# A change to a kernel

A Trainium2 kernel in raw Bass. Each change is traced through the code before it is run; then its result is given, and at the end why.

## The inputs

From the reference program:

~~~python
kernel_name = 'mk_seq_preln_d1_jaxref_r8_daf3a8'
~~~

The reference program's inputs, by name, type and shape:

~~~text
L0_attn_x: float32 [1, 2048, 256]
L0_attn_global_tokens: float32 [1, 16, 256]
L0_attn_ln_scale: float32 [256]
L0_attn_ln_bias: float32 [256]
L0_attn_Wq: float32 [256, 256]
L0_attn_Wk: float32 [256, 256]
L0_attn_Wv: float32 [256, 256]
L0_attn_Wo: float32 [256, 256]
L0_ffn_gate_w: float32 [64, 256]
L0_ffn_w_gate: float32 [64, 176, 256]
L0_ffn_w_up: float32 [64, 176, 256]
L0_ffn_w_down: float32 [64, 256, 176]
L0_ffn_sh_gate: float32 [352, 256]
L0_ffn_sh_up: float32 [352, 256]
L0_ffn_sh_down: float32 [256, 352]
~~~

## The kernel

This version passes the check below. Parts that the changes do not touch are left out, as marked.

~~~python
from contextlib import ExitStack
from itertools import groupby
import concourse.bass as bass
from concourse import mybir
F32 = mybir.dt.float32
BF16 = mybir.dt.bfloat16
I32 = mybir.dt.int32
U32 = mybir.dt.uint32
ALU = mybir.AluOpType
ACT = mybir.ActivationFunctionType
AX = mybir.AxisListType
P = 128
T, D = 2048, 256
NT = T // P
DC = D // P
H, HD, G, WIN = 16, 16, 16, 32
BLK = 64
NB = P // BLK
WK = WIN + BLK
NK = WK + G
RG = 4
NJ = H // RG
HV = HD + 1
EX, TOPK, F, FS = 64, 6, 176, 352
CAP = 2 * ((T * TOPK + EX - 1) // EX)
MAIN = 256
TPE = CAP // P
FT = F - P
W1C = 2 * P + 64 + FT
META = D
ROW = 272
ZW = 2176
ZN = EX * P * ROW // (P * ZW)
LN_EPS = 1e-5
SM_SCALE = float(HD) ** -0.5
NEG = -1e30
BIG = 1 << 15
UN = 4
YS = 6
LAST_C = 53
FC = 3
NL = 2
NTL = 4
NPAIR = (NT - NL - NTL) // 2
NTP = NTL // 2
NQ = NT // 4
WARM = (10, 3, 2)
PIECES = ((0, 1), (1, 3), (4, 4), (8, 4), (12, 4))
NORMED = (0, 1, NQ, 2 * NQ)
BY_DVE = range(2, 6)
FSP = FC * P
AHEAD = 12
FIXED = UN
LEVELS = ((1, 128), (2, 124), (2, 120), (1, 116), (1, 112), (8, 108), (8, 104), (7, 100), (8, 96), (7, 92),
          (2, 88), (7, 84), (3, 80), (2, 76), (1, 72))
BY_RANK = [P] * FIXED + [h for n, h in LEVELS for _ in range(n)]
RUNS = ((0, 20), (44, EX), (20, 44))
RANKS = [r for first, end in RUNS for r in range(first, end)]
HALF = [BY_RANK[r] for r in RANKS]
KEY = 1 << 18
WSLOT = 2 * W1C + 2 * D
class Step:
    def __init__(self, off, i=None, coef=0):
        self.off, self.i, self.coef = off, i, coef
    def __add__(self, n):
        return Step(self.off + n, self.i, self.coef)
    def __sub__(self, n):
        return self + -n
    def times(self, per, n=0):
        const = per * self.off + n
        return const if self.i is None else self.i * (per * self.coef) + const
    def turn(self, per, n=0, ring=UN):
        const = per * (self.off // ring) + n
        return const if self.i is None else self.i * (per * self.coef // ring) + const
    @property
    def slot(self):
        return self.off % UN
    @property
    def odd(self):
        return self.off % 2
    def first(self, n=1):
        return self.i is None and self.off < n
def build(nc, x, glob, ln_s, ln_b, wq, wk, wv, wo, gate, w1, w2, shg, shu, shd, out):
    rows = nc.dram_tensor("expert_rows", (EX * CAP, ROW), F32, kind="Internal").ap()
    acc_b = nc.dram_tensor("acc_b", (T, D), F32, kind="Internal").ap()
    acc_c = nc.dram_tensor("acc_c", (T, D), F32, kind="Internal").ap()
    with ExitStack() as ctx:
        def sb(name, shape, dt=F32):
            return ctx.enter_context(nc.sbuf_tensor(name, shape, dt))
        def sem(name):
            return ctx.enter_context(nc.semaphore(name))
        def sem2(name, n=2):
            return [sem(f"{name}{j}") for j in range(n)]
        PS = ctx.enter_context(nc.psum_tensor("PS", [P, 8, 512], F32))
        passed = sem("passed")
        def hold(e, sm, value):
            e.wait_ge(sm, value)
            if not isinstance(value, int):
                e.sem_inc(passed, 1)
# ... lines 100 to 113 left out
        XN = sb("XN", [P, 2, D])
# ... lines 115 to 130 left out
        QT = sb("QT", [P, 2, DC, NB, 2, BLK])
        KW = sb("KW", [P, 2, DC, NB, NK])
        VS = sb("VS", [P, UN, H, HV])
        VW = sb("VW", [P, UN, NB, H, HV])
        SMX = sb("SMX", [P, NT * D])
        SM = SMX[:, 0:2 * H * NK].rearrange("p (t h k) -> p t h k", t=2, h=H)
        XA = SMX[:, :].rearrange("p (t d) -> p t d", t=NT)
        smax = sb("smax", [P, 2, H])
        PT = sb("PT", [P, RG, NJ, P])
        rden = sb("rden", [P, H])
        AO = sb("AO", [P, 2, D])
        AOT = sb("AOT", [P, 2, DC, P])
        X1 = sb("X1", [P, NT, D])
        XR = sb("XR", [P, UN, ROW])
# ... lines 145 to 157 left out
        M = sb("M", [P, 2, EX], BF16)
# ... lines 159 to 164 left out
        tie = sb("tie", [EX, EX])
        room = sb("room", [1, EX])
        rank_at = sb("rank_at", [EX, EX])
        count_e = sb("count_e", [EX, 1])
# ... lines 169 to 180 left out
        TH = sb("TH", [P, FC, P])
        SG1 = sb("SG1", [P, FC, P])
        SH = sb("SH", [P, FC, P])
# ... lines 184 to 188 left out
        XG = sb("XG", [P, UN, 2, ROW])
        XET = sb("XET", [P, 2, DC, MAIN])
# ... lines 191 to 194 left out
        SL = sb("SL", [P, 2, 2, MAIN])
        HE = PT[:, :, :, :].rearrange("p g j q -> p (g j q)").rearrange("p (u t n) -> p u t n", u=UN, t=2)
        YE = sb("YE", [P, YS, 2, D])
        zero = sb("zero", [P, ZW])
        XB = sb("XB", [P, NT, D])
# ... lines 200 to 202 left out
        def w1_home(j):
            if j < UN:
                return W1[:, j]
            flat, k = lent[j - UN]
            return flat[:, k * WSLOT:k * WSLOT + 2 * W1C].rearrange("p (c n) -> p c n", c=DC)
        def w2_home(j):
            if j < UN:
                return W2[:, j]
            flat, k = lent[j - UN]
            return flat[:, k * WSLOT + 2 * W1C:(k + 1) * WSLOT].rearrange("p (t d) -> p t d", t=2)
# ... lines 213 to 261 left out
        silu_ready, h_ready = sem("silu_ready"), sem("h_ready")
        dn_done, y_ready = sem("dn_done"), sem("y_ready")
        y_stored = sem2("y_stored", YS)
        b_closed, out_closed = sem("b_closed"), sem("out_closed")
        c_back, b_back, out_back = sem("c_back"), sem2("b_back", 4), sem2("out_back", 4)
# ... lines 267 to 288 left out
        LB, LP, LC, LD, LE, LF = 1, 2, 3, 4, 5, 6
        def steps(step):
            for j in range(max(LP + NT + NPAIR + 1, NT + LF)):
                step(j)
        def normed(b):
            return sum(first <= b for first in NORMED)
        def live(b):
            return 0 <= b < NT
        def early(b):
            return 0 <= b < NL
        def pair_halves():
            yield 0, slice(0, 2)
            yield 1, slice(2, FC)
        def pair_ps(first, h):
            n = (2 - h) * 2 * P
            return PS[:, first + h, 0:n].rearrange("p (f t) -> p f t", t=2 * P)
        def pair_home(p):
            return (SG2, 6) if p in (NPAIR - 1, NPAIR + 1) else (SH2, 7)
        def vw_all(b):
            return 48 * (b // UN + 1) - (16 if b % UN == 0 else 0)
# ... lines 309 to 320 left out
        def rest_in_flight(engine, step):
            with engine.Fori(0, EX // AHEAD) as i:
                for j in range(AHEAD):
                    step(Step(EX + j, i, AHEAD))
            for p in range(EX + EX // AHEAD * AHEAD, 2 * EX):
                step(Step(p))
        def has(e, end):
            return e.i is not None or 0 <= e.off < end
        def even_half(e):
            return P
        def graded_half(e):
            return HALF[e.off]
        def moved(half):
            return (half + 15) // 16 * 16
        def home(e):
            return e.off % AHEAD
        def target(e):
            return e.off % 3 if e.i is not None or e.off <= LAST_C else e.off % 2
        def same_target(e):
            if e.i is None and e.off > LAST_C:
                n = 1
                while target(e - n) != target(e):
                    n += 1
                return e - n
            return e - 3
        def y_home(e):
            return e.off % YS
        def y_uses(j, end=EX):
            return (end - 1 - j) // YS + 1
        def adds_before(e, nt):
            return e.turn(32, 0, YS) if nt == 2 else e.turn(16, 16 * y_uses(y_home(e)), YS)
        def sums_before(e, nt):
            return e.times(2) if nt == 2 else e.times(1, EX)
        def tokens(v, b, n):
            return v[b * P:(b + n) * P, :].rearrange("(t p) d -> p t d", p=P)
        TAIL = (4, 7)
        NE = 3
        ctx.enter_context(nc.allow_low_precision(reason="whole numbers up to 16"))
        block = ctx.enter_context(nc.Block())
        def zero_piece(engine, t, k):
            dst = rows.rearrange("(e t p) r -> t e (p r)", t=TPE, p=P)[t].rearrange("e (h w) -> e h w", h=2)
            return engine.dma_start(dst[:, :, k * ZW:(k + 1) * ZW], zero[:, :])
        @block.sync
        def _(sp):
            def piece(q):
                t, n = PIECES[q]
                sp.dma_start(X1[:, t:t + n, :], x[t * P:(t + n) * P, :].rearrange("(t p) d -> p t d", p=P))\
                  .then_inc(x_loaded[q], 16)
            piece(0)
            sp.dma_start(lns[:, 0, :], ln_s).then_inc(ln_loaded, 16)
            sp.dma_start(lns[:, 1, :], ln_b).then_inc(ln_loaded, 16)
            for q in range(1, len(PIECES)):
                piece(q)
            chunk = "(c p) n -> p c n"
            for dst, src in ((wo_s, wo), (gate_s, gate)):
                sp.dma_start(dst[:, :, :], src.rearrange(chunk, p=P)).then_inc(wog_loaded, 16)
            sp.dma_start(shg_s[:, :, 0:FS], shg.rearrange(chunk, p=P)).then_inc(sh_loaded, 16)
            sp.dma_start(shu_s[:, :, 0:FS], shu.rearrange(chunk, p=P)).then_inc(sh_loaded, 16)
            sp.dma_start(shd_s[:, 0:2, :], shd[0:2 * P, :].rearrange(chunk, p=P)).then_inc(sh_loaded, 16)
            sp.dma_start(shd_s[0:FS - 2 * P, 2, :], shd[2 * P:FS, :]).then_inc(sh_loaded, 16)
            def weights(e, j):
                sp.dma_start(W1S[j], w1[bass.ds(e, 1)].rearrange("e p c n -> p (e c) n")).then_inc(ew_loaded[j], 16)
                sp.dma_start(W2S[j][:, 0, :], w2[bass.ds(e, 1), 0:P].rearrange("e p n -> p (e n)")).then_inc(ew_loaded[j], 16)
                sp.dma_start(W2S[j][0:FT, 1, :], w2[bass.ds(e, 1), P:F].rearrange("e p n -> p (e n)"))\
                  .then_inc(ew_loaded[j], 16)
            slots = rows.rearrange("(e s) r -> e s r", e=EX)
            def expert_rows(e, j, first, nt, half=P):
                h = moved(half)
                sp.dma_start(XG[0:h, j, 0:nt, :],
                             slots[bass.ds(e, 1), first:first + nt * h, :].rearrange("e (p t) r -> p (e t) r", t=nt))\
                  .then_inc(xg_loaded[j], 16)
            def expert(p):
                return sp.value_load(ids[0:1, bass.ds(p, 1)], min_val=0, max_val=EX - 1)
            def step(s):
                a = s
                if live(a):
                    sp.wait_ge(v_evac, a + 1)
                    if a >= UN:
                        sp.wait_ge(pv_done, RG * (a - UN + 1))
                    v = a % UN
                    sp.dma_start(VW[WIN:WK, v, 0], VS[0:BLK, a % UN]).then_inc(vw_loaded[v], 16)
                    sp.dma_start(VW[0:WK, v, 1], VS[BLK - WIN:P, a % UN]).then_inc(vw_loaded[v], 16)
                    if a > 0:
                        sp.dma_start(VW[0:WIN, v, 0], VS[P - WIN:P, (a - 1) % UN]).then_inc(vw_loaded[v], 16)
                if s == LF + 2:
                    for j in range(UN):
                        weights(j, j)
                if s == 2 * LF:
                    for t in range(TPE):
                        sp.wait_ge(tile_zeroed[t], 16 * ZN)
                    sp.wait_ge(sums_ready, 16 * 3)
            steps(step)
            sp.wait_ge(pt_done, RG * NT)
            sp.wait_ge(pv_done, RG * NT)
            sp.wait_ge(order_ready, 1)
            sp.wait_ge(routed, 1)
            for j in range(UN):
                expert_rows(j, j, 0, 2)
            for j in range(FIXED, AHEAD - 2):
                weights(expert(j), j)
            full = sp.value_load(crowded[0:1, 0:1], min_val=0, max_val=T)
            with sp.If(full < 1):
                for p in range(EX - UN):
                    sp.wait_ge(et_done, p + 1)
                    sp.wait_ge(idx_ready, p + 1)
                    n = p + UN
                    expert_rows(expert(n), n % UN, 0, 2, HALF[n])
                    if p < 2:
                        weights(expert(AHEAD - 2 + p), AHEAD - 2 + p)
                    elif p - 2 + AHEAD < EX:
                        sp.wait_ge(dn_done, p - 1)
                        weights(expert(p - 2 + AHEAD), (p - 2) % AHEAD)
            with sp.Else():
                for p in range(2):
                    sp.wait_ge(et_done, p + 1)
                    sp.wait_ge(idx_ready, p + 1)
                    expert_rows(expert(p + UN), p % UN, 0, 2)
                    weights(expert(AHEAD - 2 + p), AHEAD - 2 + p)
                with sp.Fori(0, EX // AHEAD - 1) as i:
                    for j in range(AHEAD):
                        hold(sp, et_done, i * AHEAD + (j + 3))
                        hold(sp, idx_ready, i * AHEAD + (j + 3))
                        expert_rows(expert(i * AHEAD + (j + 2 + UN)), (j + 2) % UN, 0, 2)
                        hold(sp, dn_done, i * AHEAD + (j + 1))
                        weights(expert(i * AHEAD + (j + AHEAD)), j)
                for p in range(EX - EX % AHEAD - AHEAD + 2, EX - UN):
                    sp.wait_ge(et_done, p + 1)
                    sp.wait_ge(idx_ready, p + 1)
                    expert_rows(expert(p + UN), p % UN, 0, 2)
                    if p - 2 + AHEAD < EX:
                        sp.wait_ge(dn_done, p - 1)
                        weights(expert(p - 2 + AHEAD), (p - 2) % AHEAD)
                def rest(p, j):
                    hold(sp, idx_ready, p + (EX - UN + 1))
                    hold(sp, dn_done, p + (EX - UN + 1))
                    e = expert(p)
                    expert_rows(e, j % UN, MAIN, 1)
                    weights(e, j % AHEAD)
                with sp.Fori(0, EX // AHEAD) as i:
                    for j in range(AHEAD):
                        rest(i * AHEAD + j, EX + j)
                for p in range(EX - EX % AHEAD, EX):
                    rest(p, EX + p)
                sp.wait_ge(order_ready, 1)
            last = Step(LAST_C)
            sp.wait_ge(y_stored[y_home(last)], last.turn(32, 32, YS))
            sp.wait_ge(dn_done, LAST_C + 2)
            sp.dma_start(XB[:, :, :], tokens(acc_c, 0, NT)).then_inc(c_back, 16)
            sp.wait_ge(b_closed, 1)
            for k in range(4):
                sp.dma_start(XA[:, k * NQ:(k + 1) * NQ, :], tokens(acc_b, k * NQ, NQ)).then_inc(b_back[k], 16)
            sp.wait_ge(out_closed, 1)
            sp.wait_ge(summed, 4)
            for k in range(4):
                sp.dma_start(XB[:, k * NQ:(k + 1) * NQ, :], tokens(out, k * NQ, NQ)).then_inc(out_back[k], 16)
            for k in range(4):
                sp.wait_ge(summed, 9 + k)
                sp.dma_start(tokens(out, k * NQ, NQ), X1[:, k * NQ:(k + 1) * NQ, :]).then_inc(out_stored, 16)
            sp.wait_ge(out_stored, 16 * 4)
        @block.tensor
        def _(pe):
            def warm(n):
                for _ in range(n):
                    pe.matmul(PS[0:WK, 5, 0:P], ident[:, 0:WK], ident[:, :], start=True, stop=True)
            pe.wait_ge(ident_ready, 1)
            warm(WARM[0])
            def global_keys():
                pe.wait_ge(gkv_loaded, 16 * 3)
                for c in range(DC):
                    for d in range(DC):
                        mm = pe.matmul(PS[:, 0, c * G:(c + 1) * G], wk_s[:, d, c * P:(c + 1) * P], gT[:, d, :],
                                       start=(d == 0), stop=(d == DC - 1))
                mm.then_inc(glob_done, 1)
            def global_values():
                for d in range(DC):
                    mm = pe.matmul(PS[WK:NK, 5, 0:D], gT[:, d, :], wv_s[:, d, :], start=(d == 0), stop=(d == DC - 1),
                                   tile_position=(0, WK))
                mm.then_inc(glob_done, 1)
            def queries_keys(a, e1):
                if a > 0:
                    pe.wait_ge(qk_evac, a)
                else:
                    pe.wait_ge(wq_loaded, 16)
                pe.wait_ge(xt_evac, a + 1)
                if early(e1):
                    pe.wait_ge(sg_ready, e1 + 1)
                for ps, w in ((Q_ps, wq_s), (K_ps, wk_s)):
                    for k in range(DC):
                        for m in range(DC):
                            mm = pe.matmul(ps[:, k, :], w[:, m, k * P:(k + 1) * P], xnT[:, a % 2, m, :],
                                           start=(m == 0), stop=(m == DC - 1))
                mm.then_inc(qk_done, 1)
            def step(s):
                a, b1, b2, c, d1, d2, e1, e2 = (s - k for k in (0, LB, LP, LC, LD, LE, LE, LF))
                if live(b1):
                    pe.wait_ge(qk_evac, b1 + 1)
                    if b1 == 0:
                        pe.wait_ge(glob_evac, 1)
                    else:
                        pe.wait_ge(s_read, RG * b1)
                    if b1 > 1:
                        pe.wait_ge(pt_evac, RG * (b1 - 1))
                    for half in range(2):
                        for k in range(DC):
                            for w in range(NB):
                                for g in (2 * half, 2 * half + 1):
                                    r = slice(32 * g, 32 * g + 32)
                                    mm = pe.matmul(S_ps[:, g, NB * k + w, :],
                                                   QT[r, b1 % 2, k, w].rearrange("p e q -> p (e q)"),
                                                   KW[r, b1 % 2, k, w, :], start=True, stop=True)
                        mm.then_inc(s_done, 1)
                if live(d1):
                    pe.wait_ge(x2_ready, d1 + 1)
                    if d1 > 0:
                        pe.wait_ge(gexp_ready, d1)
                        pe.wait_ge(topi_ready, d1)
                    if d1 > 1:
                        pe.wait_ge(pos_read, d1 - 1)
                    for k in range(DC):
                        mm = pe.transpose(X2T_ps[:, k, :], XR[:, d1 % UN, k * P:(k + 1) * P], ident[:, :])
                    mm.then_inc(x2t_done, 1)
                if live(a):
                    if a in BY_DVE:
                        pe.wait_ge(xn_by_dve, a - BY_DVE.start + 1)
                    else:
                        pe.wait_ge(xn_ready, a + 1 - (len(BY_DVE) if a >= BY_DVE.stop else 0))
                    if c >= 0:
                        pe.wait_ge(ao_ready, c + 1)
                    if a == 0:
                        pe.wait_ge(ident_ready, 1)
                    else:
                        pe.wait_ge(xt_evac, a)
                    for k in range(DC):
                        mm = pe.transpose(XT_ps[:, k, :], XN[:, a % 2, k * P:(k + 1) * P], ident[:, :])
                    mm.then_inc(xt_done, 1)
                    if a == 0:
                        global_keys()
                    elif a < LP:
                        warm(WARM[1])
                    if a < LP:
                        queries_keys(a, e1)
                if live(c):
                    pe.wait_ge(ao_ready, c + 1)
                    for k in range(DC):
                        mm = pe.transpose(AOT_ps[:, k, :], AO[:, c % 2, k * P:(k + 1) * P], ident[:, :])
                    mm.then_inc(aot_done, 1)
                if early(e2):
                    pe.wait_ge(sh_mul, e2 + 1)
                    for f in range(FC):
                        mm = pe.matmul(down_ps, SH[:, f, :], shd_s[:, f, :], start=(f == 0), stop=(f == FC - 1))
                    mm.then_inc(shd_done, 1)
                if early(e1):
                    pe.wait_ge(qk_evac, min(a, NT))
                    if e1 > 0:
                        pe.wait_ge(sg_ready, e1)
# ... lines 576 to 582 left out
                def transposes(n):
                    pe.wait_ge(exp_ready, RG * b2 + n + 1)
                    if live(b1):
                        pe.wait_ge(s_read, RG * b1 + n + 1)
                    if b2 > 0:
                        pe.wait_ge(pt_evac, RG * (b2 - 1) + n + 1)
                    for k in range(NJ):
                        mm = pe.transpose(PT_ps[:, n, k, :], SM[:, b2 % 2, NJ * n + k, :], ident[:, :])
                    mm.then_inc(pt_done, 1)
# ... lines 592 to 674 left out
            def pair_up(p, halves):
                b = NL + 2 * p
                if p > 0:
                    pe.wait_ge(sh2_ready, 2 * p)
                for h, fs in halves:
                    for f in range(fs.start, fs.stop):
                        for k in range(DC):
                            mm = pe.matmul(pair_ps(2, h)[:, f - fs.start, :], shu_s[:, k, f * P:(f + 1) * P],
                                           X2T[:, b:b + 2, k, :], start=(k == 0), stop=(k == DC - 1))
                    mm.then_inc(u2_done, 1)
# ... lines 685 to 698 left out
            B = NT - 1
            def placed(d2):
                pe.wait_ge(m_ready, d2 + 1)
                pe.wait_ge(macc_ready, d2)
                pe.wait_ge(pos_read, d2)
                pe.wait_ge(x1_ready, min(d2 + 2, NT))
                pe.matmul(last_pos_ps, tri[:, :], M[:, d2 % 2, :], start=True, stop=False)
                pe.matmul(last_pos_ps, ones[:, :], Macc[:, :], start=False, stop=True).then_inc(pos_done, 1)
            def rows_turned(d1):
                pe.wait_ge(x2_ready, d1 + 1)
                pe.wait_ge(gexp_ready, d1)
                pe.wait_ge(topi_ready, d1)
                pe.wait_ge(pos_read, B - 3)
                for k in range(DC):
                    mm = pe.transpose(X2T_ps[:, k, :], XR[:, d1 % UN, k * P:(k + 1) * P], ident[:, :])
                mm.then_inc(x2t_done, 1)
            def scored(d1):
                pe.wait_ge(x2t_evac, d1 + 1)
                for k in range(DC):
                    mm = pe.matmul(gate_ps, X2T[:, d1, k, :], gate_s[:, k, :], start=(k == 0), stop=(k == DC - 1))
                mm.then_inc(gate_done, 1)
            def attended_turned(c):
                pe.wait_ge(ao_ready, c + 1)
                for k in range(DC):
                    mm = pe.transpose(AOT_ps[:, k, :], AO[:, c % 2, k * P:(k + 1) * P], ident[:, :])
                mm.then_inc(aot_done, 1)
            def projected(c):
                pe.wait_ge(aot_evac, c + 1)
                pe.wait_ge(x1_ready, c)
                pe.wait_ge(pos_read, c - 1)
                for k in range(DC):
                    mm = pe.matmul(WO_ps, AOT[:, c % 2, k, :], wo_s[:, k, :], start=(k == 0), stop=(k == DC - 1))
                mm.then_inc(vo_done, 1)
            def turned(n):
                pe.wait_ge(exp_ready, RG * B + n + 1)
                pe.wait_ge(pt_evac, RG * (B - 1) + n + 1)
                for k in range(NJ):
                    mm = pe.transpose(PT_ps[:, n, k, :], SM[:, B % 2, NJ * n + k, :], ident[:, :])
                mm.then_inc(pt_done, 1)
# ... lines 738 to 797 left out
            def experts(nt, end, half):
                def rows_t(e):
                    h = half(e)
                    pe.wait_ge(xg_loaded[e.slot], e.turn(16, 16))
                    if not e.first(2):
                        pe.wait_ge(et_evac, e.times(1, -1))
                    for t in range(nt):
                        for d in range(DC):
                            mm = pe.transpose(PS[:, e.odd, d * MAIN + t * h:d * MAIN + (t + 1) * h],
                                              XG[0:h, e.slot, t, d * P:(d + 1) * P], ident[0:h, 0:h])
                    mm.then_inc(et_done, 1)
# ... lines 809 to 823 left out
                def down_head(e, opens):
                    j, h = home(e), half(e)
                    c = slice(e.odd * D, (e.odd + 1) * D)
                    for t in range(nt):
                        pe.matmul(PS[0:h, 5 + t, c], HE[:, e.slot, 0, t * h:(t + 1) * h], W2S[j][:, 0, :],
                                  start=opens, stop=False)
                def down_tail(e, closes):
                    j, h = home(e), half(e)
                    c = slice(e.odd * D, (e.odd + 1) * D)
                    for t in range(nt):
                        r = slice(64 * t, 64 * t + FT)
                        mm = pe.matmul(PS[0:h, 5 + t, c], HE[r, e.slot, 1, t * h:(t + 1) * h], W2S[j][r, 1, :],
                                       start=False, stop=closes)
                    mm.then_inc(dn_done, 1)
                def down(e):
                    pe.wait_ge(h_ready, e.times(2, 2))
                    pe.wait_ge(y_ready, sums_before(e, nt))
                    down_head(e, True)
                    down_tail(e, True)
                def down_two(e):
                    pe.wait_ge(h_ready, e.times(2, 4))
                    pe.wait_ge(w2_doubled, e.times(1, 2))
                    if not e.first():
                        pe.wait_ge(y_ready, sums_before(e, nt))
                    down_head(e, True)
                    down_head(e + 1, False)
                    down_tail(e, False)
                    down_tail(e + 1, True)
                def step_one(e):
                    if has(e + 1, end):
                        hidden(e + 1)
                    if has(e + 2, end):
                        rows_t(e + 2)
                    down(e)
                def step(e):
                    if has(e + 2, end):
                        hidden(e + 2)
                    if has(e + 4, end):
                        rows_t(e + 4)
                    if e.odd:
                        down_two(e - 1)
# ... lines 865 to 881 left out
            def closing():
                pair_gate(NPAIR)
                pair_up(NPAIR, pair_halves())
                pair_gate(NPAIR + 1)
                pair_down(NPAIR)
                pair_up(NPAIR + 1, pair_halves())
                pair_down(NPAIR + 1)
# ... lines 889 to 897 left out
        def _(act):
# ... lines 899 to 905 left out
            def normalise(a):
                if a in NORMED or a == BY_DVE.stop:
                    act.wait_ge(norm_ready, normed(a))
                if a >= 2:
                    act.wait_ge(xt_done, a - 1)
                act.activation(XN[:, a % 2, :], X1[:, a, :], ACT.Identity,
                               bias=shift1[:, a:a + 1], scale=scale1[:, a:a + 1]).then_inc(xn_ready, 1)
            normalise(0)
            def globals_in():
                act.wait_ge(glob_done, 1)
                gk = PS[:, 0, 0:DC * G].rearrange("p (c g) -> p c g", c=DC)
                for t in range(2):
                    for k in range(NB):
                        a = act.copy(KW[:, t, :, k, WK:NK], gk)
                a.then_inc(glob_evac, 1)
            def exps(b, g):
                act.wait_ge(max_ready, 2 * b + g // 2 + 1)
                for k in range(NJ):
                    h = NJ * g + k
                    i = act.activation(SM[:, b % 2, h], SM[:, b % 2, h], ACT.Exp, bias=smax[:, b % 2, h:h + 1])
                i.then_inc(exp_ready, 1)
            def pt_copies(b, first):
                for n in (first, first + 1):
                    act.wait_ge(pt_done, RG * b + n + 1)
                    if b > 0:
                        act.wait_ge(pv_done, RG * (b - 1) + n + 1)
                    act.copy(PT[0:NK, n], PT_ps[:, n]).then_inc(pt_evac, 1)
# ... lines 933 to 1018 left out
            B = NT - 1
            def rows_out(d1):
                act.wait_ge(x2t_done, d1 + 1)
                act.copy(X2T[:, d1], X2T_ps).then_inc(x2t_evac, 1)
            def attended_out(c):
                act.wait_ge(aot_done, c + 1)
                act.wait_ge(vo_done, c + LC - 1)
                act.copy(AOT[:, c % 2], AOT_ps).then_inc(aot_evac, 1)
            def router_exps(d1):
                act.wait_ge(gmax_ready, d1 + 1)
                act.wait_ge(topi_ready, d1 + 1)
                act.wait_ge(wts_ready, d1)
                act.activation(etop[:, :], top[:, 0:TOPK], ACT.Exp, bias=gmax[:, 0:1], accum_out=esum[:, 0:1])
                act.activation(gexp[:, :], gate_ps, ACT.Exp, bias=gmax[:, 0:1],
                               accum_out=gsum[:, 0:1]).then_inc(gexp_ready, 1)
            def pair_tanh(p):
                for h, fs in pair_halves():
                    act.wait_ge(g2_done, 2 * p + h + 1)
                    if p > 0:
                        act.wait_ge(sg2_ready, 2 * (p - 1) + h + 1)
                    act.activation(TH2[:, fs, :], pair_ps(0, h), ACT.Tanh, scale=0.5).then_inc(th2_ready, 1)
# ... lines 1040 to 1055 left out
            def experts(nt, end, half):
                def silus(e):
                    q, n = e.odd, nt * half(e)
                    act.wait_ge(gu_done, e.times(1, 1))
                    if not e.first(2):
                        act.wait_ge(h_ready, e.times(2, -2))
                    act.activation(SL[:, q, 0, 0:n], PS[:, 2 + q, 0:n], ACT.Silu).then_inc(silu_ready, 1)
                    act.wait_ge(gt_done, e.times(1, 1))
                    act.activation(SL[0:FT, q, 1, 0:n], PS[0:FT, TAIL[q], 0:n], ACT.Silu).then_inc(silu_ready, 1)
                def weighted(e):
                    h = half(e)
                    act.wait_ge(dn_done, e.times(1, 2 - e.odd if nt == 2 else 1))
                    act.wait_ge(idx_ready, e.times(1, 1))
                    if not e.first(YS):
                        act.wait_ge(y_stored[y_home(e)], adds_before(e, nt))
                    for t in range(nt):
                        act.mul(YE[0:h, y_home(e), t, :], PS[0:h, 5 + t, e.odd * D:(e.odd + 1) * D],
                                wsel[0:h, home(e), t:t + 1]).then_inc(y_ready, 1)
                def doubled(e):
                    j = home(e)
                    act.wait_ge(ew_loaded[j], e.turn(48, 48, AHEAD))
                    act.copy(W2S[j][64:64 + FT, 1, :], W2S[j][0:FT, 1, :]).then_inc(w2_doubled, 1)
                def step_one(e):
                    if has(e + 1, end):
                        silus(e + 1)
                    weighted(e)
                def step(e):
                    if has(e + 2, end):
                        silus(e + 2)
                        doubled(e + 2)
                    if e.odd:
                        weighted(e - 1)
                        weighted(e)
# ... lines 1089 to 1097 left out
            def closing():
                for p in range(NPAIR, NPAIR + NTP):
                    for h, fs in pair_halves():
                        act.wait_ge(g2_done, 2 * p + h + 1)
                        if p > NPAIR:
                            act.wait_ge(sh2_ready, 2 * (p - 1) + h + 1)
                        elif p > 0:
                            act.wait_ge(sg2_ready, 2 * (p - 1) + h + 1)
                        act.activation(TH2[:, fs, :], pair_ps(0, h), ACT.Silu).then_inc(th2_ready, 1)
# ... lines 1107 to 1115 left out
        def _(dve):
# ... lines 1117 to 1124 left out
                def __init__(self, sem, s, per, base=0):
                    self.sem, self.s, self.per, self.n, self.base = sem, s, per, 0, base
                def __call__(self, ins, held=False):
                    self.n += 1
                    ins.then_inc(self.sem, 1)
                    value = self.s.times(self.per, self.base + self.n)
                    if held:
                        hold(dve, self.sem, value)
                    else:
                        dve.wait_ge(self.sem, value)
                def end(self):
                    assert self.n == self.per, (self.n, self.per)
            def moments(q):
                first, n = PIECES[q]
                dve.wait_ge(x_loaded[q], 16)
                for t in range(first, first + n):
                    dve.bn_stats(stats[:, t, :], X1[:, t, :]).then_inc(stat1, 1)
                for t in range(first, first + n):
                    dve.wait_ge(stat1, t + 1)
                    dve.bn_aggr(mv1[:, t, :], stats[:, t, :]).then_inc(var1_ready, 1)
# ... lines 1145 to 1147 left out
            def global_values():
                dve.wait_ge(glob_done, 2)
                for t in range(UN):
                    for k in range(NB):
                        i = dve.tensor_copy(VW[WK:NK, t, k, :, 0:HD], PS[WK:NK, 5, 0:D].rearrange("p (h v) -> p h v", h=H))
                i.then_inc(glob_values, 1)
            def clear():
                dve.memset(Macc[:, :], 0.0)
                dve.memset(ones[:, :], 1.0)
                dve.memset(XR[:, :, META:ROW], 0.0)
                dve.memset(shg_s[:, :, FS:FSP], 0.0)
                dve.memset(shu_s[:, :, FS:FSP], 0.0)
                dve.memset(shd_s[FS - 2 * P:P, 2, :], 0.0)
            def split(v):
                return v.rearrange("p (c k) n -> p c k n", c=DC)
            linked = [0]
            def link(ins):
                linked[0] += 1
                ins.then_inc(dve_l, 1)
                dve.wait_ge(dve_l, linked[0])
            def signal(ins, sm, value):
                ins.then_inc(sm, 1)
                dve.wait_ge(sm, value)
# ... lines 1171 to 1182 left out
            def weights(d2):
                wts = XR[:, d2 % UN, META + TOPK:META + 2 * TOPK]
                dve.wait_ge(gexp_ready, d2 + 1)
                link(dve.scalar_tensor_tensor(out=wsum[:, :], in0=gsum[:, :], scalar=1e-20, in1=esum[:, :],
                                              op0=ALU.mult, op1=ALU.add))
                link(dve.reciprocal(winv[:, :], wsum[:, :]))
                dve.tensor_scalar(wts, etop[:, :], winv[:, 0:1], None, ALU.mult).then_inc(wts_ready, 1)
            def marks(d2, ps=pos_ps):
                dve.wait_ge(pos_done, d2 + 1)
                signal(dve.tensor_tensor(hotp[:, :, :], hot[:, d2 % 2],
                                         ps.unsqueeze(1).broadcast_to([P, TOPK, EX]), ALU.mult), pos_read, d2 + 1)
            def choice(d1):
                dve.wait_ge(gate_done, d1 + 1)
                if d1 > 0:
                    dve.wait_ge(gexp_ready, d1)
                link(dve.max(top[:, :], gate_ps))
                dve.tensor_scalar(gmax[:, :], top[:, 0:1], -1.0, None, ALU.mult).then_inc(gmax_ready, 1)
                signal(dve.max_index(topi[:, :], top[:, :], gate_ps), topi_ready, d1 + 1)
            def slots(d2):
                link(dve.tensor_reduce(place[:, :], hotp[:, :, :], AX.X, ALU.add))
                link(dve.tensor_scalar(over[:, :], place[:, :], float(CAP - 1), float(BIG), ALU.is_gt, ALU.mult))
                link(dve.scalar_tensor_tensor(out=slotf[:, :], in0=XR[:, d2 % UN, META:META + TOPK], scalar=float(CAP),
                                              in1=place[:, :], op0=ALU.mult, op1=ALU.add))
                if d2 >= UN:
                    dve.wait_ge(slot_stored[d2 % UN], 96 * (d2 // UN))
                signal(dve.tensor_tensor(slot[:, d2 % UN, :], slotf[:, :], over[:, :], ALU.add), slot_ready, d2 + 1)
# ... lines 1209 to 1219 left out
            def rows(c):
                dve.wait_ge(var_ready, c + 1)
                dve.wait_ge(rstd_ready, c + 1)
                if c >= UN:
                    dve.wait_ge(slot_stored[c % UN], 96 * (c // UN))
                dve.tensor_scalar(XR[:, c % UN, 0:D], X1[:, c, :], mv3[:, 0:1], rstd3[:, 0:1],
                                  ALU.subtract, ALU.mult).then_inc(x2_ready, 1)
            def attended(b2):
                dve.wait_ge(pv_done, RG * (b2 + 1))
                if b2 >= 2:
                    dve.wait_ge(aot_done, b2 - 1)
                link(dve.reciprocal(rden[:, :], O_ps[:, :, HD]))
                dve.tensor_tensor(AO[:, b2 % 2, :].rearrange("p (h v) -> p h v", h=H), O_ps[:, :, 0:HD],
                                  rden[:, :].unsqueeze(2).broadcast_to([P, H, HD]), ALU.mult).then_inc(ao_ready, 1)
# ... lines 1234 to 1306 left out
            def pair_add(p):
                dve.wait_ge(d2_done, p + 1)
                for t in range(2):
                    b = NL + 2 * p + t
                    dve.scalar_tensor_tensor(out=X1[:, b, :], in0=PS[:, pair_home(p)[1], t * D:(t + 1) * D],
                                             scalar=res_shift[:, b:b + 1], in1=X1[:, b, :],
                                             op0=ALU.add, op1=ALU.add).then_inc(sh_add, 1)
            def pair_product(p):
                for h, fs in pair_halves():
                    dve.wait_ge(th2_ready, 2 * p + h + 1)
                    if p > 0:
                        dve.wait_ge(sh2_ready, 2 * (p - 1) + h + 1)
                    dve.scalar_tensor_tensor(out=SG2[:, fs, :], in0=TH2[:, fs, :], scalar=1.0, in1=pair_ps(0, h),
                                             op0=ALU.add, op1=ALU.mult).then_inc(sg2_ready, 1)
            def pair_hidden(p):
                for h, fs in pair_halves():
                    dve.wait_ge(u2_done, 2 * p + h + 1)
                    dve.wait_ge(sg2_ready, 2 * p + h + 1)
                    if 0 < p < NPAIR - 1:
                        dve.wait_ge(d2_done, p)
                    dve.scalar_tensor_tensor(out=pair_home(p)[0][:, fs, :], in0=SG2[:, fs, :], scalar=0.5, in1=pair_ps(2, h),
                                             op0=ALU.mult, op1=ALU.mult).then_inc(sh2_ready, 1)
            for s in range(NT + 1):
                step(s)
            B = NT - 1
# ... lines 1332 to 1375 left out
            def order():
                dve.wait_ge(order_done, 1)
                link(dve.tensor_tensor(excess[:, :], sorted_ps, room[:, :], ALU.subtract))
                link(dve.tensor_reduce(most[:, :], excess[:, :], AX.X, ALU.max))
                link(dve.tensor_scalar(spill[:, :], most[:, :], 0.0, None, ALU.max))
                link(dve.tensor_copy(crowded[:, :], spill[:, :]))
                link(dve.tensor_copy(ids[:, :], order_ps[0:1, :]))
                dve.tensor_copy(by_rank[:, :], order_ps).then_inc(order_ready, 1)
# ... lines 1384 to 1394 left out
            def experts(nt, end, half):
# ... lines 1396 to 1415 left out
                def rows_t(e):
                    n = nt * half(e)
                    dve.wait_ge(et_done, e.times(1, 1))
                    if not e.first(2):
                        dve.wait_ge(gt_done, e.times(1, -1))
                    dve.tensor_copy(XET[:, e.odd, :, 0:n],
                                    PS[:, e.odd, :].rearrange("p (c n) -> p c n", c=DC)[:, :, 0:n]).then_inc(et_evac, 1)
                def product(e):
                    q, n = e.odd, nt * half(e)
                    dve.wait_ge(silu_ready, e.times(2, 1))
                    if not e.first(UN):
                        dve.wait_ge(dn_done, e.times(1, 1 - UN))
                    dve.tensor_tensor(HE[:, e.slot, 0, 0:n], SL[:, q, 0, 0:n], PS[:, 2 + q, MAIN:MAIN + n], ALU.mult)\
                       .then_inc(h_ready, 1)
                def tail_products(e):
                    q, h = e.odd, half(e)
                    dve.wait_ge(silu_ready, e.times(2, 2))
                    for t in range(nt):
                        c = slice(t * h, (t + 1) * h)
                        i = dve.tensor_tensor(HE[64 * t:64 * t + FT, e.slot, 1, c], SL[0:FT, q, 1, c],
                                              PS[64:64 + FT, TAIL[q], c], ALU.mult)
                    i.then_inc(h_ready, 1)
                lead = nt
                def ahead(e):
                    if has(e, end):
                        product(e)
                    if has(e + lead, end):
                        rows_t(e + lead)
                    if has(e, end):
                        tail_products(e)
                        choices(e)
                def step(e):
                    ahead(e + nt)
# ... lines 1449 to 1451 left out
                if nt == 2:
                    pair_add(NPAIR - 2)
                    pair_add(NPAIR - 1)
                choices(first)
                product(first)
                if nt == 1:
                    tail_products(first)
                    rest_in_flight(dve, step)
                else:
                    rows_t(first + 2)
                    tail_products(first)
                    ahead(first + 1)
                    in_flight(dve, step, half is even_half)
            def tail_product(p):
                hid = pair_home(p)[0]
                for h, fs in pair_halves():
                    dve.wait_ge(th2_ready, 2 * p + h + 1)
                    dve.wait_ge(u2_done, 2 * p + h + 1)
                    dve.tensor_tensor(hid[:, fs, :], TH2[:, fs, :], pair_ps(2, h), ALU.mult).then_inc(sh2_ready, 1)
            def closing():
                def add_quarter(k, part, nth):
                    x1 = X1[:, k * NQ:(k + 1) * NQ, :]
                    signal(dve.tensor_tensor(x1, x1, part[:, k * NQ:(k + 1) * NQ, :], ALU.add), summed, nth)
                dve.wait_ge(d2_done, NPAIR)
                dve.wait_ge(c_back, 16)
                for k in range(4):
                    add_quarter(k, XB, 1 + k)
                tail_product(NPAIR)
                for k in range(4):
                    dve.wait_ge(b_back[k], 16)
                    add_quarter(k, XA, 5 + k)
                tail_product(NPAIR + 1)
                for k in range(3):
                    dve.wait_ge(out_back[k], 16)
                    add_quarter(k, XB, 9 + k)
                pair_add(NPAIR)
                pair_add(NPAIR + 1)
                dve.wait_ge(sh_add, NT)
                dve.wait_ge(out_back[3], 16)
                add_quarter(3, XB, 12)
            with dve.If(full < 1):
                experts(2, EX, graded_half)
                closing()
            with dve.Else():
                experts(2, EX, even_half)
                experts(1, 2 * EX, even_half)
                dve.wait_ge(order_ready, 1)
                closing()
        @block.gpsimd
        def _(pool):
            count = [0]
            def link(ins):
                count[0] += 1
                ins.then_inc(cst, 1)
                pool.wait_ge(cst, count[0])
            pool.memset(power[:, :], -0.5)
            link(pool.memset(ident[:, :], 0.0))
            pool.affine_select(out=ident[:, :], in_=ident[:, :], compare_op=ALU.not_equal, fill=1.0, base=0,
                               pattern=[[-1, P]], channel_multiplier=1).then_inc(ident_ready, 1)
            pool.iota(iota_e[:, :], pattern=[[1, EX]], base=0, channel_multiplier=0, allow_small_or_imprecise_dtypes=True)
            pool.iota(token1[:, :], pattern=[[P, NT]], base=1, channel_multiplier=1,
                      allow_small_or_imprecise_dtypes=True).then_inc(init_done, 1)
            def norms(first, n):
                r = slice(first, first + n)
                mean, var, p = mv1[:, r, 0], mv1[:, r, 1], power[:, 0:n]
                pool.wait_ge(var1_ready, first + n)
                link(pool.tensor_scalar(vt1[:, r], var, 1.0 + LN_EPS, LN_EPS * LN_EPS, ALU.mult, ALU.add))
                pool.tensor_scalar(neg1[:, r], mean, -1.0, None, ALU.mult)
                link(pool.tensor_tensor(scale1[:, r], vt1[:, r], p, ALU.pow))
                pool.tensor_tensor(shift1[:, r], neg1[:, r], scale1[:, r], ALU.mult).then_inc(norm_ready, 1)
            def residual_norms(first, n):
                r = slice(first, first + n)
                var, p = mv1[:, r, 1], power[:, 0:n]
                link(pool.tensor_scalar(rt2[:, r], var, LN_EPS, None, ALU.add))
                link(pool.tensor_tensor(rt1[:, r], rt2[:, r], p, ALU.pow))
                pool.tensor_tensor(res_shift[:, r], neg1[:, r], rt1[:, r], ALU.mult)
                pool.tensor_scalar(res_scale[:, r], rt1[:, r], 1.0, None, ALU.add).then_inc(res_ready, 1)
            norms(0, 1)
            pool.memset(tri[:, :], 1.0)
            link(pool.memset(mask[:, :, :], 0.0))
            for e in range(2):
                mk = mask[e * BLK:(e + 1) * BLK, :, 0:WK]
                link(pool.affine_select(out=mk, in_=mk, compare_op=ALU.is_gt, fill=NEG, base=0,
                                        pattern=[[0, NB], [1, WK]], channel_multiplier=-1))
                link(pool.affine_select(out=mk, in_=mk, compare_op=ALU.is_ge, fill=NEG, base=WIN,
                                        pattern=[[0, NB], [-1, WK]], channel_multiplier=1))
            pool.memset(mask[:, 0, 0:WIN], NEG).then_inc(mask_ready, 1)
            norms(1, NQ - 1)
            link(pool.affine_select(out=tri[:, :], in_=tri[:, :], compare_op=ALU.is_gt, fill=0.0, base=0,
                                    pattern=[[1, P]], channel_multiplier=-1))
            pool.wait_ge(zero_ready, 1)
            pool.wait_ge(wq_loaded, 16)
            pool.wait_ge(wog_loaded, 16 * 2)
            for k in range(ZN):
                zero_piece(pool, 0, k).then_inc(tile_zeroed[0], 16)
            norms(NQ, NQ)
            norms(2 * NQ, 2 * NQ)
            residual_norms(0, NQ)
            residual_norms(NQ, NT - NQ)
            for k in range(ZN):
                zero_piece(pool, 1, k).then_inc(tile_zeroed[1], 16)
            def order_constants():
                pool.memset(YE[:, UN:YS, :, :], 0.0)
                pool.iota(expert_col[:, :], pattern=[[0, P]], base=0, channel_multiplier=1, allow_small_or_imprecise_dtypes=True)
                link(pool.iota(tie[:, 0:FIXED], pattern=[[-1, FIXED]], base=FIXED, channel_multiplier=0,
                               allow_small_or_imprecise_dtypes=True))
                pool.tensor_scalar(tie[:, 0:FIXED], tie[:, 0:FIXED], float(KEY), None, ALU.mult)
                first = 0
                for h, run in groupby(HALF):
                    n = len(list(run))
                    pool.memset(room[:, first:first + n], 2.0 * h)
                    first += n
                first = 0
                for rank_0, end in RUNS:
                    n = end - rank_0
                    pool.iota(rank_at[:, first:first + n], pattern=[[1, n]], base=rank_0, channel_multiplier=0,
                              allow_small_or_imprecise_dtypes=True)
                    first += n
                pool.iota(tie[:, FIXED:EX], pattern=[[-1, EX - FIXED]], base=EX - 1 - FIXED, channel_multiplier=0,
                          allow_small_or_imprecise_dtypes=True).then_inc(order_const, 1)
            def step(s):
                b1, c, d1, d2 = s - LB, s - LC, s - LD, s - LE
                def root(c):
                    pool.wait_ge(var_ready, c + 1)
                    if c > 0:
                        pool.wait_ge(x2_ready, c)
                    pool.tensor_tensor(rstd3[:, :], veps[:, :], power[:, 0:1], ALU.pow).then_inc(rstd_ready, 1)
                if live(c) and c < NT - 1:
                    root(c)
                if s == LF + 3:
                    order_constants()
                if c * 2 in range(ZN):
                    for k in (2 * c, 2 * c + 1):
                        zero_piece(pool, 2, k).then_inc(tile_zeroed[2], 16)
                if live(d1):
                    if d1 >= UN:
                        pool.wait_ge(slot_stored[d1 % UN], 96 * (d1 // UN))
                    pool.tensor_copy(XR[:, d1 % UN, META + 2 * TOPK:META + 2 * TOPK + 1], token1[:, d1:d1 + 1])\
                        .then_inc(token_ready, 1)
                if live(d2):
                    pool.wait_ge(pos_done, d2 + 1)
                    pool.wait_ge(m_ready, d2 + 1)
                    if d2 > 0:
                        pool.wait_ge(macc_ready, d2)
                    pool.tensor_tensor(Macc[:, :], Macc[:, :], M[:, d2 % 2, :], ALU.add).then_inc(macc_ready, 1)
                    if d2 < TPE:
                        pool.wait_ge(tile_zeroed[d2], 16 * ZN)
                    pool.wait_ge(slot_ready, d2 + 1)
                    pool.wait_ge(wts_ready, d2 + 1)
                    pool.wait_ge(token_ready, d2 + 1)
                    if live(b1 + 1):
                        pool.wait_ge(s_done, 2 * (b1 + 2))
                    elif b1 >= NT:
                        pool.wait_ge(pv_done, RG * NT)
                    for k in range(TOPK):
                        if c == NT - 1 and k == TOPK // 2:
                            root(c)
                        pool.indirect_dma_start(rows, bass.IndirectOffsetOnAxis(ap=slot[:, d2 % UN, k:k + 1], axis=0),
                                                XR[:, d2 % UN, :], None, bounds_check=EX * CAP - 1,
                                                oob_is_err=False).then_inc(slot_stored[d2 % UN], 16)
            steps(step)
            for t in range(UN):
                pool.wait_ge(slot_stored[t], 96 * NT // UN)
            pool.sem_inc(routed, 1)
            pool.wait_ge(order_ready, 1)
            full = pool.value_load(crowded[0:1, 0:1], min_val=0, max_val=T)
            def added(e, target, nt, h):
                for t in range(nt):
                    hold(pool, y_ready, sums_before(e, nt) + (t + 1))
                    pool.indirect_dma_start(target, bass.IndirectOffsetOnAxis(ap=dest[0:h, home(e), t:t + 1], axis=0),
                                            YE[0:h, y_home(e), t, :], None, bounds_check=T - 1, oob_is_err=False,
                                            compute_op=ALU.add).then_inc(y_stored[y_home(e)], 16)
            def main(e, h):
                hold(pool, idx_ready, e.times(1, 1))
                if not e.first(3):
                    before = same_target(e)
                    hold(pool, y_stored[y_home(before)], before.turn(32, 32, YS))
                added(e, (acc_b, out, acc_c)[target(e)], 2, h)
            def main_even(e):
                main(e, P)
            def main_graded(e):
                main(e, moved(HALF[e.off]))
            def rest(e):
                hold(pool, idx_ready, e.times(1, 1))
                before = e - 1
                hold(pool, y_stored[y_home(before)], before.turn(16, 16 * y_uses(y_home(before)) + 16, YS))
                added(e, acc_b, 1, P)
            pool.wait_ge(sums_ready, 16 * 3)
            def landed(nt):
                for j in range(YS):
                    uses = y_uses(j) if nt == 2 else y_uses(j, 2 * EX)
                    pool.wait_ge(y_stored[j], 16 * (uses + y_uses(j)))
            with pool.If(full < 1):
                in_flight(pool, main_graded, False)
            with pool.Else():
                in_flight(pool, main_even, True)
                landed(2)
                rest_in_flight(pool, rest)
                landed(3)
            last_b = Step(EX - 2)
            pool.wait_ge(y_stored[y_home(last_b)], last_b.turn(32, 32, YS))
            pool.sem_inc(b_closed, 1)
            landed(2)
            pool.sem_inc(out_closed, 1)
def kernel(**inputs):
    import numpy as _np
    import concourse.bacc as _bacc
    from concourse import mybir as _mybir
    from concourse.bass_utils import run_bass_kernel_spmd as _run
    a = {k: _np.asarray(v) for k, v in inputs.items()}
    wg = a["L0_ffn_w_gate"].transpose(0, 2, 1)
    wu = a["L0_ffn_w_up"].transpose(0, 2, 1)
    w1 = _np.zeros((EX, D, W1C), wg.dtype)
    w1[:, :, 0:P] = wg[:, :, 0:P]
    w1[:, :, P:2 * P] = wu[:, :, 0:P]
    w1[:, :, 2 * P:2 * P + FT] = wg[:, :, P:F]
    w1[:, :, 2 * P + 64:W1C] = wu[:, :, P:F]
    data = [
        ("x", a["L0_attn_x"].reshape(T, D)), ("glob", a["L0_attn_global_tokens"].reshape(G, D).T),
        ("ln_s", a["L0_attn_ln_scale"].reshape(DC, P).T), ("ln_b", a["L0_attn_ln_bias"].reshape(DC, P).T),
        ("wq", a["L0_attn_Wq"].T), ("wk", a["L0_attn_Wk"].T), ("wv", a["L0_attn_Wv"].T), ("wo", a["L0_attn_Wo"].T),
# ... lines 1673 to 1679 left out
    for name, v in data:
        v = _np.ascontiguousarray(v)
        arrays[f"in_{name}"] = v
        args.append(nc.dram_tensor(f"in_{name}", v.shape, _mybir.dt.from_np(v.dtype), kind="ExternalInput").ap())
    args.append(nc.dram_tensor("out", (T, D), F32, kind="ExternalOutput").ap())
# ... lines 1685 to 1688 left out
~~~

## The check

Each version is built for the chip and then run in the instruction-level simulator with its race detector on. The run must end, and the outputs must be finite and agree with the reference within bounds. A version can fail by a data race, a semaphore race, a deadlock, NaN or inf, wrong values, a read of memory that it has not written, or a refusal by the build. The simulator fills memory that was never written with NaN and refuses most reads of bytes that still belong to an earlier tile.

## Change 1, to the kernel above

~~~diff
--- before.py
+++ after.py
@@ -462,6 +462,7 @@
                 for p in range(EX - EX % AHEAD, EX):
                     rest(p, EX + p)
                 sp.wait_ge(order_ready, 1)
+                sp.wait_ge(dn_done, 2 * EX)
             last = Step(LAST_C)
             sp.wait_ge(y_stored[y_home(last)], last.turn(32, 32, YS))
             sp.wait_ge(dn_done, LAST_C + 2)
@@ -1559,7 +1560,7 @@
                 first = 0
                 for h, run in groupby(HALF):
                     n = len(list(run))
-                    pool.memset(room[:, first:first + n], 2.0 * h)
+                    pool.memset(room[:, first:first + n], 1.0)
                     first += n
                 first = 0
                 for rank_0, end in RUNS:
~~~

### Trace

1. Hunk one adds `sp.wait_ge(dn_done, 2 * EX)` (128) at the end of SP's Else branch. Hunk two writes 1.0 instead of `2.0 * h` into every entry of `room` [1, 64] on Pool. No shape, bank or index changes.

2. Effect of `room`. `order()` forms `sorted_ps - room`, takes the maximum, clamps it at 0 and copies it to `crowded`. There are 2048*6 = 12288 choices over 64 experts, so the largest count is at least 192 and `crowded` is at least 191. `value_load` allows up to T = 2048, and no expert can exceed that. `full < 1` is false on every engine, so the Else code now runs. `room` has no other printed reader, so ids and ranks stay as they were. The memset is legal and covers the same slices as before.

3. Can the new wait be met? `down_tail` increments `dn_done` once per expert, after the loop over t. The main pass gives 64 and `experts(1, 2 * EX, even_half)` gives 64 more, which makes exactly 128. PE needs rows and weights from SP, all issued before the wait. SP's next work is the XB load, whose consumer is `closing()`, after the experts. No cycle appears.

4. What does the wait guard? Of the 12 homes, 8 are lent from other buffers, WSLOT = 2*368 + 512 = 1248 words each. The last `rest` has p = 63 and waits for `dn_done` 63 + 61 = 124, so experts 124 to 127 (homes 4 to 7) may still be reading weights. The later wait for 55 is weaker. If XB is lent to any of those homes, its load would overwrite live weights; 128 closes this whichever homes XB has. The table `lent` is left out.

5. SP's main fallback loop. First p = 0, 1: rows 4, 5 and weights 10, 11. `Fori` runs i = 0..3: at i=0, j=0 it waits et 3, loads rows 6 into slot 2, waits dn 1 and loads weights 12 into home 0. At i=3, j=11 it loads rows 53 (slot 1) and weights 59. The tail starts at p = 50: rows 54, weights 60; it ends with rows 63. No gap and no duplicate. Waits equal those of the graded branch with n = p - 2.

6. SP's rest loop. p = 0: idx and dn at 61, rows of item 64 into slot 0 (last used by 60, finished), weights into home 64 % 12 = 4 (last used by 52). PE's `step_one(64)` needs rows 66, p = 2, `dn_done` 63, already met. Middle p = 30: dn 91 means item 90 is done, the last user of slot 94 % 4 = 2. p = 63 needs only 124. Rows are 256 to 383 of CAP 384, in bounds, zeroed by the third tile's pieces.

7. Do Pool's counts hold across the two passes? Home 4 has 10 main uses, 320. Item 64 waits 16*10 + 16*10 = 320. Home 0 has 11, and item 66 waits 176 + 176 = 352. `rest(64)` waits on item 63, home 3: 160 + 176 + 16 = 352, its full main count. `landed(3)` for home 0 is 16*(22+11) = 528 = 352 + 176. These agree.

8. PE and ACT handover: `y_ready` for item 64 is 64 + 64 = 128, the two per expert of the main pass. Item 127 waits 191, so bank 5 is evacuated before each new `start=True`; the Trainium skill's PSUM page has that flag clear the whole bank's bits, and no group is open then.

9. Could acc_c be read early? SP waits `y_stored[5]` at 32*8 + 32 = 288, nine uses, through item 53. Beyond that, ACT reuses YE only after `y_stored`, PE waits `y_ready`, and dn 128 follows, so every main add has landed. acc_b is read after `b_closed`, which follows `landed(3)`. The DMA page requires full completion counts between accumulates to the same bytes; `same_target` and `before` wait for these.

10. Does `target` suit the unrolled and looped items alike? In a loop it is off % 3, with stride 12, consistent; `same_target` assumes no looped item beyond 53. `in_flight` is left out, so that bound cannot be traced. `choices`, `hidden` and parts of `experts` are also left out.

11. Weighing: the run is moved to a complete fallback whose counts agree, and the added wait covers its one short place. The riskiest access is the XB load over lent weights, closed by `sp.wait_ge(dn_done, 2 * EX)`. Results should be the same sums in another order. The forecast is a pass, with the unseen `in_flight` as the main doubt.

Verdict before the run: it passes the check (chance of passing: 84 in 100).

### Result

The version passed the check.

## Why change 1 passed

A near version failed with a data race:

~~~text
RaceCondition: Single-core race (core 0)
WRITE(XB) without proper synchronization with prior op READ(XB) which is PE instruction #3037, but this WRITE is only synchronized with PE instructions through #3028. The current op is SDMA packets on HWDGE queue of SP (qSPDynamicHW) engines 0,1,2,3,4,5,6,7,8,9,10,11,12,13,14,15 (#572 on engine 0).
Prior Instruction I-9092 :  PE Matmult wait:S[y_ready]>=188 out=[dt.float32@PS_set+2560:[[4096, 128], [1, 256]]] in=[dt.float32@XB_set+736:[[4096, 128], [1, 256]], dt.float32@PT_set:[[2048, 128], [1, 128]]] start_tensor_calc=True stop_tensor_calc=False tile_size=(128, 128) tile_position=(0, 0) 
[cut]
~~~

From that version to this one:

~~~diff
--- before.py
+++ after.py
@@ -463,4 +463,5 @@
                     rest(p, EX + p)
                 sp.wait_ge(order_ready, 1)
+                sp.wait_ge(dn_done, 2 * EX)
             last = Step(LAST_C)
             sp.wait_ge(y_stored[y_home(last)], last.turn(32, 32, YS))
~~~

The weak place is the load of `acc_c` into `XB`, whose bytes are lent out as expert weights. The near version's message shows it: a PE matmul waiting for `y_ready` 188 reads `XB_set+736`. In the second pass `sums_before` is off + 64, so this is item 124, home 124 % 12 = 4. Offset 736 is 2 * W1C, the start of the W2 part of the first lent slot. SP's last `rest` waits for `dn_done` 63 + 61 = 124, which covers items 0 to 123 only. The following `sp.wait_ge(dn_done, LAST_C + 2)` asks for 55, long since met.

That 55 suits the graded branch. Item 54 is then done, and homes 4, 5 and 6 were last used by items 52, 53 and 54. XB's 4096 words hold three slots of 1248; that they are homes 4 to 6 is likely, since `lent` is not printed. The second pass uses those homes again for items 124 to 126. `sp.wait_ge(dn_done, 2 * EX)` waits for all 128 increments of `down_tail`, hence for every such read.

The rule comes from the code and the message: a DMA may overwrite lent bytes only after the last matmul that reads them. The 1.0 in `room` only makes `full` positive, so that the fallback runs.

On a chip. No chip run of this version is shown, and a pass in the simulator leaves that open.

The trace in hindsight. The forecast was right. Step 4 decided it: it found 63 + 61 = 124, named items 124 to 127 in homes 4 to 7, and called the wait for 55 weaker. Step 3 showed that 128 can be reached. Step 5 holds too: its n is not the graded branch's variable `n = p + UN` but the loop's `i * AHEAD + j`, which it leaves unnamed; with n = p - 2 the loop's waits n + 3 and n + 1 are the graded branch's p + 1 and p - 1. Recounted and right: 320, 352 and 528 in step 7, 288 in step 9. The near message settles that home 4 lies in XB, which step 4 left open with `lent`. Step 10 left `in_flight` open; the pass shows no fault there on this input.

To carry over. When a change sends a run down a longer fallback, take each buffer lent to it and check that the wait before its reuse counts the fallback's last reader, not the short path's.
